# Loop-count registers for the attention pairs and the expert tiles are made on demand instead of from hand-given ranges

A Trainium2 kernel in raw Bass, reviewed for correctness before it was run.

## The reference

~~~python
import numpy as np
import jax
import jax.numpy as jnp
def _softmax(x, axis=-1):
    return jax.nn.softmax(x, axis=axis)
def _gelu(x):
    return jax.nn.gelu(x, approximate=True)
def _silu(x):
    return jax.nn.silu(x)
def _sigmoid(x):
    return jax.nn.sigmoid(x)
def _layernorm(x, axis=-1, eps=1e-05):
    m = jnp.mean(x, axis=axis, keepdims=True)
    v = jnp.var(x, axis=axis, keepdims=True)
    return (x - m) / jnp.sqrt(v + eps)
def _scatter_add(tgt, idx, src, axis=0):
    return tgt.at[idx].add(src)
def _segment_sum(src, seg, n):
    return jax.ops.segment_sum(src, seg, n)
kernel_name = 'mk_prb_d1_jaxref_r8_8adad0'
def setup_inputs(seed: int=0):
    np.random.seed(seed)
    _w = jnp.asarray
    def _L0_attn_setup():
        import jax, jax.numpy as jnp
        import numpy as np
        D_MODEL = 256
        H = 16
        HKV = 4
        DS = 32
        DG = 32
        DV = 64
        B, T = (2, 512)
        MB = 64
        LW = 128
        ROPE_BASE = 10000.0
        NEG_INF = -1000000000.0
        def _rope(x, pos, base):
            d = x.shape[-1]
            inv_freq = 1.0 / base ** (jnp.arange(0, d, 2, dtype=jnp.float32) / d)
            ang = pos.astype(jnp.float32)[:, None] * inv_freq
            cos, sin = (jnp.cos(ang), jnp.sin(ang))
            x1, x2 = jnp.split(x, 2, axis=-1)
            return jnp.concatenate([x1 * cos - x2 * sin, x2 * cos + x1 * sin], axis=-1)
        key = jax.random.key(seed)
        ks = jax.random.split(key, 8)
        w = lambda k, sh: jax.random.normal(k, sh, jnp.float32) * 0.02
        return {'x': jax.random.normal(ks[0], (B, T, D_MODEL), jnp.float32), 'Wq_sem': w(ks[1], (D_MODEL, H * DS)), 'Wk_sem': w(ks[2], (D_MODEL, HKV * DS)), 'Wq_geo': w(ks[3], (D_MODEL, H * DG)), 'Wk_geo': w(ks[4], (D_MODEL, HKV * DG)), 'Wv': w(ks[5], (D_MODEL, HKV * DV)), 'Wo': w(ks[6], (H * DV, D_MODEL)), 'logit_scale': jnp.zeros((H,), jnp.float32)}
    _L0_attn_in = _L0_attn_setup()
    def _L0_ffn_setup():
        import jax, jax.numpy as jnp
        import numpy as np
        TOP_K = 4
        NUM_EXPERTS = 16
        key = jax.random.key(seed)
        ks = jax.random.split(key, 6)
        B, S, H, I, E = (2, 128, 256, 224, NUM_EXPERTS)
        return {'x': jax.random.normal(ks[0], (B, S, H), dtype=jnp.float32), 'router_w': jax.random.normal(ks[1], (E, H), dtype=jnp.float32) * 0.02, 'expert_bias': jnp.zeros((E,), dtype=jnp.float32), 'gate_proj': jax.random.normal(ks[2], (E, H, I), dtype=jnp.float32) * 0.02, 'up_proj': jax.random.normal(ks[3], (E, H, I), dtype=jnp.float32) * 0.02, 'down_proj': jax.random.normal(ks[4], (E, I, H), dtype=jnp.float32) * 0.02}
    _L0_ffn_in = _L0_ffn_setup()
    _d = {'L0_attn_x': _L0_attn_in['x'], 'L0_attn_Wq_sem': _L0_attn_in['Wq_sem'], 'L0_attn_Wk_sem': _L0_attn_in['Wk_sem'], 'L0_attn_Wq_geo': _L0_attn_in['Wq_geo'], 'L0_attn_Wk_geo': _L0_attn_in['Wk_geo'], 'L0_attn_Wv': _L0_attn_in['Wv'], 'L0_attn_Wo': _L0_attn_in['Wo'], 'L0_attn_logit_scale': _L0_attn_in['logit_scale'], 'L0_ffn_router_w': _L0_ffn_in['router_w'], 'L0_ffn_expert_bias': _L0_ffn_in['expert_bias'], 'L0_ffn_gate_proj': _L0_ffn_in['gate_proj'], 'L0_ffn_up_proj': _L0_ffn_in['up_proj'], 'L0_ffn_down_proj': _L0_ffn_in['down_proj']}
    _x0 = _d['L0_attn_x']
    _d['L0_attn_x'] = jax.random.normal(jax.random.fold_in(jax.random.key(seed), 1), (2, 1024, 256), dtype=_x0.dtype)
    del _x0
    return _d
def reference(L0_attn_x, L0_attn_Wq_sem, L0_attn_Wk_sem, L0_attn_Wq_geo, L0_attn_Wk_geo, L0_attn_Wv, L0_attn_Wo, L0_attn_logit_scale, L0_ffn_router_w, L0_ffn_expert_bias, L0_ffn_gate_proj, L0_ffn_up_proj, L0_ffn_down_proj):
    def _L0_attn_ref(x, Wq_sem, Wk_sem, Wq_geo, Wk_geo, Wv, Wo, logit_scale):
        import jax, jax.numpy as jnp
        import numpy as np
        D_MODEL = 256
        H = 16
        HKV = 4
        DS = 32
        DG = 32
        DV = 64
        B, T = (2, 512)
        MB = 64
        LW = 128
        ROPE_BASE = 10000.0
        NEG_INF = -1000000000.0
        def _rope(x, pos, base):
            d = x.shape[-1]
            inv_freq = 1.0 / base ** (jnp.arange(0, d, 2, dtype=jnp.float32) / d)
            ang = pos.astype(jnp.float32)[:, None] * inv_freq
            cos, sin = (jnp.cos(ang), jnp.sin(ang))
            x1, x2 = jnp.split(x, 2, axis=-1)
            return jnp.concatenate([x1 * cos - x2 * sin, x2 * cos + x1 * sin], axis=-1)
        Bq, Tq = (x.shape[0], x.shape[1])
        split = lambda y, h, d: y.reshape(Bq, Tq, h, d).transpose(0, 2, 1, 3)
        q_sem = split(x @ Wq_sem, H, DS)
        k_sem = split(x @ Wk_sem, HKV, DS)
        q_geo = split(x @ Wq_geo, H, DG)
        k_geo = split(x @ Wk_geo, HKV, DG)
        v = split(x @ Wv, HKV, DV)
        pos = jnp.arange(Tq)
        q_geo = _rope(q_geo, pos, ROPE_BASE)
        k_geo = _rope(k_geo, pos, ROPE_BASE)
        remote = Tq - LW
        nblk = remote // MB
        pool = lambda a: jnp.concatenate([a[:, :, :remote].reshape(Bq, HKV, nblk, MB, a.shape[-1]).mean(axis=3), a[:, :, remote:]], axis=2)
        k_sem2, k_geo2, v2 = (pool(k_sem), pool(k_geo), pool(v))
        k_pos = jnp.concatenate([jnp.arange(nblk) * MB + (MB - 1), jnp.arange(remote, Tq)])
        rep = lambda a: jnp.repeat(a, H // HKV, axis=1)
        k_sem2, k_geo2, v2 = (rep(k_sem2), rep(k_geo2), rep(v2))
        scores = jnp.einsum('bhqd,bhkd->bhqk', q_sem, k_sem2) * (1.0 / jnp.sqrt(float(DS))) + jnp.einsum('bhqd,bhkd->bhqk', q_geo, k_geo2) * (1.0 / jnp.sqrt(float(DG)))
        scores = scores * jnp.exp(logit_scale)[None, :, None, None]
        mask = k_pos[None, :] <= pos[:, None]
        scores = jnp.where(mask[None, None], scores, NEG_INF)
        probs = jax.nn.softmax(scores, axis=-1)
        out = jnp.einsum('bhqk,bhkd->bhqd', probs, v2)
        out = out.transpose(0, 2, 1, 3).reshape(Bq, Tq, H * DV)
        return out @ Wo
    def _L0_ffn_ref(x, router_w, expert_bias, gate_proj, up_proj, down_proj):
        import jax, jax.numpy as jnp
        import numpy as np
        TOP_K = 4
        NUM_EXPERTS = 16
        logits = jnp.einsum('bsh,eh->bse', x, router_w) + expert_bias
        scores = jax.nn.softmax(logits, axis=-1)
        top_w, top_idx = jax.lax.top_k(scores, TOP_K)
        top_w = top_w / jnp.sum(top_w, axis=-1, keepdims=True)
        g = jnp.einsum('bsh,khe->bske', x, gate_proj)
        u = jnp.einsum('bsh,khe->bske', x, up_proj)
        act = jax.nn.silu(g) * u
        out = jnp.einsum('bske,keh->bskh', act, down_proj)
        sel = jnp.take_along_axis(out, top_idx[..., None], axis=2)
        return jnp.sum(sel * top_w[..., None], axis=2)
    x = L0_attn_x
    xn = _layernorm(x, axis=-1)
    x = x + _L0_attn_ref(xn, L0_attn_Wq_sem, L0_attn_Wk_sem, L0_attn_Wq_geo, L0_attn_Wk_geo, L0_attn_Wv, L0_attn_Wo, L0_attn_logit_scale) + _L0_ffn_ref(xn, L0_ffn_router_w, L0_ffn_expert_bias, L0_ffn_gate_proj, L0_ffn_up_proj, L0_ffn_down_proj)
    return x
_drawn_inputs = setup_inputs
def setup_inputs(seed=0):
    import zlib
    import numpy as np
    out = dict(_drawn_inputs(seed))
    spreads = {'L0_attn_logit_scale': (0.0, 0.8), 'L0_ffn_expert_bias': (0.0, 0.8)}
    factors = {'L0_attn_Wq_sem': 8.0,
     'L0_attn_Wk_sem': 8.0,
     'L0_attn_Wq_geo': 8.0,
     'L0_attn_Wk_geo': 8.0,
     'L0_attn_Wv': 4.061,
     'L0_attn_Wo': 4.108,
     'L0_ffn_router_w': 8.0,
     'L0_ffn_gate_proj': 7.07,
     'L0_ffn_up_proj': 6.986,
     'L0_ffn_down_proj': 6.98}
    for name, (base, spread) in spreads.items():
        noise = np.random.default_rng([zlib.crc32(name.encode()), seed]).standard_normal(out[name].shape)
        drawn = base * np.exp(spread * noise) if base else spread * noise
        out[name] = jnp.asarray(drawn.astype(out[name].dtype))
    for name, factor in factors.items():
        out[name] = (out[name] * factor).astype(out[name].dtype)
    return out
~~~

## The kernel before

This version passed the check below.

Parts that the change does not touch are left out, as marked.

~~~python
from contextlib import ExitStack
import concourse.bass as bass
from concourse import mybir
F32 = mybir.dt.float32
F32R = mybir.dt.float32r
BF16 = mybir.dt.bfloat16
I32 = mybir.dt.int32
U32 = mybir.dt.uint32
ALU = mybir.AluOpType
ACT = mybir.ActivationFunctionType
AX = mybir.AxisListType
P = 128
NB, T, D = 2, 1024, 256
N = NB * T
TB = T // P
NT = N // P
DC = D // P
H, HKV, DS, DV = 16, 4, 32, 64
RH = DS // 2
G = H // HKV
KD = HKV * DS
MB, LW = 64, 128
NBLK = (T - LW) // MB
NKEY = NBLK + LW
HK = H * NBLK
HALF = HK // 2
E, K, I = 16, 4, 224
IH = I // 2
NS = N * K // P + E - 1
NROW = N * K
EPS = 1e-5
NEG = -1e9
SCALE = 1.0 / float(DS) ** 0.5
DMA = 16
WGU, WDN = DC * 2 * I, 2 * D
WHL = WGU + WDN
REMOTE = TB - 1
EARLY = E - 2 * (REMOTE - 1)
GROUPS, GT = 4, 4
UNITS = NB * HKV
CHUNK = NT * K // UNITS
# ... lines 42 to 47 left out
CK, NCK = columns(("ident", P), ("cos", TB * RH), ("sin", TB * DS), ("hide", TB * NBLK), ("any", TB), ("more", TB), ("even", TB))
CA, NCA = columns(("below", P), ("pool", 2), ("iota_e", E), ("iota_j", NS), ("iota_p", P), ("column", NT * K), ("row", 1), ("trash", NS),
                  ("pad_row", 1), ("carry", E * NT))
CC, NCC = columns(("heads", H), ("pair", 2), ("quad", G), ("hide_l", NKEY), ("copies", HKV * P))
def build(nc, x, wq_sem, wk_sem, wq_geo, wk_geo, wv, wo, logit_scale, router_w, expert_bias, gate, up, down,
# ... lines 53 to 55 left out
    xn_d = nc.dram_tensor("xn_rows", (N + P, D), F32, kind="Internal").ap()
    part_d = nc.dram_tensor("attended_rows", (N, D), F32, kind="Internal").ap()
    y_d = nc.dram_tensor("expert_rows", (NROW + NS * P, D), F32, kind="Internal").ap()
    ds = bass.ds
    ctx = ExitStack()
    with ctx:
        base = (nc.sbuf_base + 63) // 64 * 64
        class Region:
            def __init__(self, start, size):
                self.start, self.at, self.end = start, start, start + size
            def take(self, name, shape, dtype=F32):
# ... lines 67 to 73 left out
                return t
        class Spans:
            def __init__(self, *regions):
                self.regions = regions
            def room(self, size):
# ... lines 79 to 88 left out
        KEEP, ATT = 3808, 16384
        LOOP = 229368 // 32 * 32 - base - E * 2 * WHL * 4 - KEEP - ATT
        ctx.enter_context(nc.sbuf_tensor("arena", [P, (229368 - base) // 128 * 32], F32))
# ... lines 92 to 142 left out
        S_SIZE = 26112
# ... lines 144 to 220 left out
        bank = [ctx.enter_context(nc.psum_tensor(f"bank{n}", [P, 512], F32)) for n in range(8)]
# ... lines 222 to 227 left out
        def sem(name):
            return ctx.enter_context(nc.semaphore(name))
# ... lines 230 to 239 left out
        pair_ready, pair_used = sem("pair_ready"), sem("pair_used")
        inverse_done, lists_ready = sem("inverse_done"), sem("lists_ready")
        kv_in, q_in, hscale_ready, lscale_ready = sem("kv_in"), sem("q_in"), sem("hscale_ready"), sem("lscale_ready")
        wqT_done, rep_done, rep_kept, wv_done = sem("wqT_done"), sem("rep_done"), sem("rep_kept"), sem("wv_done")
        wqT_ready, wrep_ready = sem("wqT_ready"), sem("wrep_ready")
        diagonals_ready = sem("diagonals_ready")
        set_done, set_kept = sem("set_done"), sem("set_kept")
        l_q, l_qs, l_qsT, l_rope, l_qt, l_qT = (sem("l_" + n) for n in ("q_done", "qs_done", "qsT_ready", "roped", "q_turned", "qT_ready"))
        l_read = sem("l_s_read")
        l_s, l_max, l_ex, l_p, l_t, l_pT, l_pv, l_osb = (
            sem("l_" + n) for n in ("s_done", "max_ready", "exp_ready", "p_ready", "turned", "pT_ready", "pv_done", "o_ready"))
        l_ot, l_oT, l_pt, l_prT, l_o = (sem("l_" + n) for n in ("o_turned", "oT_ready", "p_turned", "prT_ready", "all_done"))
        lx_in = sem("lx_in")
        xc_in, xr_in = several("xc_in"), several("xr_in")
        c_xt, c_xT, c_q, c_rope, c_qt, c_qT, c_s, c_d, c_ex, c_p, c_pt, c_pT, c_o, c_out, c_stored, c_rot, c_masked, c_max = (
            several("c_" + n) for n in ("x_turned", "xT_ready", "q_done", "roped", "q_turned", "qT_ready", "s_done", "d_ready", "exp_ready",
                                        "p_ready", "p_turned", "pT_ready", "o_done", "out_ready", "out_stored", "rotated", "masked", "max_ready"))
        c_sum, c_all, c_rec = sem("c_sum_ready"), sem("c_all_ready"), sem("c_rec_ready")
        gathered, scattered = several("gathered", 4), several("scattered", 4)
        in_idx, out_idx, x_turned, xh_ready, xl_ready, gu_done, sg_ready = (
            sem(n) for n in ("in_idx", "out_idx", "x_turned", "xh_ready", "xl_ready", "gu_done", "sg_ready"))
        av_ready, av_turned, ah_ready, al_ready, y_done, y_ready = (
            sem(n) for n in ("av_ready", "av_turned", "ah_ready", "al_ready", "y_done", "y_ready"))
        part_in, yv_in, total_ready, t_link, out_stored = sem("part_in"), several("yv_in", 4), several("total_ready", 4), several("t_link"), sem("out_stored")
        block = ctx.enter_context(nc.Block())
        L_BANKS = (1, 2, 3, 5)
        def rows(dram, t, n=1):
            return dram[ds(t * P, n * P), :]
        def of_expert(w, e):
            width = WGU if w in (wgu, wgu_h, wgu_l) else WDN
            return w[:, ds(e * width, width)]
        def load_expert(eng, e, arrived):
            gate_v = gate.rearrange("e (c p) n -> p e c n", p=P)
            up_v = up.rearrange("e (c p) n -> p e c n", p=P)
            down_v = down.rearrange("e (c p) n -> p e c n", p=IH)
            gu = of_expert(wgu, e).rearrange("p (c n) -> p c n", c=DC)
            dn = of_expert(wdn, e).rearrange("p (c n) -> p c n", c=2)
            eng.dma_start(gu[:, :, 0:I], gate_v[:, ds(e, 1), :, :].rearrange("p o c n -> p (o c) n")).then_inc(arrived, DMA)
            eng.dma_start(gu[:, :, I:2 * I], up_v[:, ds(e, 1), :, :].rearrange("p o c n -> p (o c) n")).then_inc(arrived, DMA)
            eng.dma_start(dn, down_v[:, ds(e, 1), :, :].rearrange("p o c n -> p (o c) n")).then_inc(arrived, DMA)
        class Pair:
            def __init__(self, i, off=0, counts=None):
                self.i, self.off, self.counts = i, off, counts
            @property
            def number(self):
                return self.i + self.off
            @property
            def par(self):
                return self.off % 2
            @property
            def first(self):
                return self.counts is None and self.off == 0
            def more(self, k):
                return Pair(self.i, self.off + k, self.counts)
            @property
            def exists(self):
                return self.counts is not None or 0 <= self.off < REMOTE
            def count(self, k):
                return self.counts[self.off + k] if self.counts else self.off + k
        def pairs(eng, body, lo, hi):
            body(Pair(0, 0))
            with eng.Fori(0, (REMOTE - 3) // 2) as r:
                counts = {v: eng.to_reg(2 * r + v) for v in range(1 + lo, 3 + hi)}
                for off in (1, 2):
                    body(Pair(2 * r, off, counts))
            for off in range(REMOTE - 2, REMOTE):
                body(Pair(0, off))
        ROUND = 8
        class Tile:
            def __init__(self, i, r, counts=None):
                self.i, self.r, self.counts = i, r, counts
            def __add__(self, d):
                return Tile(self.i, self.r + d, self.counts)
            @property
            def exists(self):
                return self.r >= 0 and (self.counts is not None or self.r < NS)
            @property
            def number(self):
                return self.i * ROUND + self.r
            @property
            def place(self):
                return self.r % 4
            @property
            def par(self):
                return self.r % 2
            @property
            def done(self):
                return self.counts[0][self.r + 1] if self.counts else self.r + 1
            def first_there(self):
                return self.counts is None and self.r < 4
            def dmas(self, more=0):
                lap = self.r // 4 + more
                return self.counts[1][lap] if self.counts else lap * DMA
        def steps(eng, step, rounds, tiles, laps):
            for r in range(-2, ROUND + 1):
                step(Tile(0, r))
            with eng.Fori(1, rounds) as i:
                counts = ({v: eng.to_reg(ROUND * i + v) for v in range(tiles[0], tiles[1] + ROUND)},
                          {v: eng.to_reg((ROUND // 4 * i + v) * DMA) for v in laps})
                for r in range(1, ROUND + 1):
                    step(Tile(i, r, counts))
            for r in range(ROUND * rounds + 1, NS + 1):
                step(Tile(0, r))
        @block.sync
        def _(sp):
            x_v = x.rearrange("b (t p) d -> p b t d", p=P)
            for q in range(GROUPS):
                for b in range(NB):
                    sp.dma_start(x_all[:, 2 * q:2 * q + 2, b, :], x_v[:, b, 2 * q:2 * q + 2, :]).then_inc(x_in[q], DMA)
            by_chunk = lambda w: w.rearrange("(c p) n -> p c n", p=P)
            sp.dma_start(rw[:, :], router_w).then_inc(const_in, DMA)
            sp.dma_start(ck[:, :], const_k).then_inc(const_in, DMA)
            sp.dma_start(wkr[:, :, 0:KD], by_chunk(wk_geo)).then_inc(const_in, DMA)
            sp.dma_start(ca[:, :], const_a).then_inc(const_in, DMA)
            sp.dma_start(wks[:, :, :], by_chunk(wk_sem)).then_inc(kv_in, DMA)
            sp.dma_start(wv_s[:, :, :], by_chunk(wv)).then_inc(kv_in, DMA)
            sp.dma_start(lscale[:, :], logit_scale.rearrange("(a h) -> a h", a=1).to_broadcast([P, H])).then_inc(kv_in, DMA)
            sp.dma_start(cc[:, :], const_c).then_inc(kv_in, DMA)
            sp.dma_start(ebias[:, :], expert_bias.rearrange("(a e) -> a e", a=1).to_broadcast([P, E])).then_inc(kv_in, DMA)
            sp.dma_start(wqs[:, :, :], by_chunk(wq_sem)).then_inc(q_in, DMA)
            sp.dma_start(wqg[:, :, :], by_chunk(wq_geo)).then_inc(q_in, DMA)
            sp.dma_start(wo_s[:, :, :], wo.rearrange("(c p) n -> p c n", p=P)).then_inc(q_in, DMA)
            sp.wait_ge(zeros_ready, 1)
            sp.dma_start(xn_d[N:N + P, :], zero[:, :]).then_inc(zero_stored, DMA)
            for q in range(GROUPS):
                sp.wait_ge(xn_ready, GT * (q + 1))
                sp.dma_start(xn_d[q * GT * P:(q + 1) * GT * P, :].rearrange("(s p) d -> p s d", p=P), xnb[q % 2][:, :, :]).then_inc(xn_stored[q % 2], DMA)
            for u in range(NB):
                sp.dma_start(xr[u][:, :], rows(x_rows, u * TB + REMOTE)).then_inc(lx_in, DMA)
            with sp.Fori(0, EARLY) as e:
                load_expert(sp, e, w_early)
            for u in range(NB):
                sp.wait_ge(c_out[u], 1)
                sp.dma_start(part_d[(2 * REMOTE + u) * P:(2 * REMOTE + u + 1) * P, :], xr[u][:, :]).then_inc(c_stored[u], DMA)
            def load_normalised(i, n=None):
                for u in range(NB):
                    if n is not None:
                        sp.wait_ge(c_xt[u], n)
                    sp.dma_start(xc[u][:, :], rows(xn_d, 2 * i + u)).then_inc(xc_in[u], DMA)
# ... lines 379 to 427 left out
        def _(gp):
# ... lines 429 to 438 left out
            AHEAD = 6
# ... lines 440 to 452 left out
            LAPS = (NS - AHEAD) // 4
            with gp.Fori(0, LAPS) as i:
                count = [gp.to_reg(4 * i + v) for v in range(1, AHEAD + 5)]
                for r in range(4):
                    gather((r + AHEAD) % 4, count[r + AHEAD], count[r + AHEAD - 4])
# ... lines 458 to 463 left out
        def _(act):
# ... lines 465 to 483 left out
            for b in range(NB):
                nc.scalar.copy(kgeo_t[:, b, 0:NBLK], bank[7][:, b * 2 * TB:b * 2 * TB + NBLK])
                nc.scalar.copy(kgeo_t[:, b, NBLK:NKEY], bank[7][:, (1 + b) * P:(2 + b) * P])
                nc.scalar.activation(x_keys[:, :, b, 0:NBLK], x_sum[:, b, :, 0:NBLK], ACT.Copy, scale=1.0 / MB)
                last = nc.scalar.copy(x_keys[:, :, b, NBLK:NKEY], xT[1][:, 2 + b, :, :])
            last.then_inc(keys_kept, 1)
# ... lines 490 to 496 left out
            for n in range(2 * HKV):
                g = n % HKV
                act.wait_ge(rep_done, n + 1)
                nc.scalar.activation((rep_s if n < HKV else rep_g)[:, g, :, :], bank[(5, 6, 2, 3)[n % 4]][:, 0:NB * NKEY].rearrange("p (b k) -> p b k", b=NB),
                                     ACT.Copy, scale=hscale[:, g:g + 1]).then_inc(rep_kept, 1)
            for b in range(NB):
                act.wait_ge(set_done, b + 1)
# ... lines 504 to 539 left out
                if n < EARLY:
                    split_high(n)
            l_keep(UNITS - 1)
            for u in range(NB):
                act.wait_ge(l_ot, u + 1)
                for m in range(2):
                    last = nc.scalar.copy(oT[u][:, 4 * m:4 * m + 4, :], bank[((1, 2), (3, 5))[u][m]][:, :].rearrange("p (h n) -> p h n", h=4))
                last.then_inc(l_oT, 1)
                act.wait_ge(l_pt, u + 1)
                nc.scalar.copy(prT[u][0:HALF, 0, :], bank[(6, 4)[u]][0:HALF, 0:P])
                nc.scalar.copy(prT[u][:, 1, :], bank[(6, 4)[u]][0:HALF + 1, P:D]).then_inc(l_prT, 1)
            def x_keep(u, t):
                act.wait_ge(c_xt[u], t.count(1))
                nc.scalar.copy(xcT[u][t.par][:, :, :], bank[u][:, 0:D].rearrange("p (c n) -> p c n", c=DC)).then_inc(c_xT[u], 1)
            def p_keep(u, t):
                act.wait_ge(c_pt[u], t.count(1))
                nc.scalar.copy(prT[u][0:HALF, 0, :], bank[u][0:HALF, D:D + P])
                nc.scalar.copy(prT[u][:, 1, :], bank[u][0:HALF + 1, D + P:2 * D]).then_inc(c_pT[u], 1)
            def attention_act(t):
                for u in range(NB):
                    act.wait_ge(c_qt[u], t.count(1))
                    nc.scalar.copy(qrT[u][:, :, :], bank[4 + u][:, :].rearrange("p (g n) -> p g n", g=HKV)).then_inc(c_qT[u], 1)
                pair_left = t.counts is not None or t.off < REMOTE - 1
                if pair_left:
                    act.wait_ge(w_late, (t.number + 1) * 6 * DMA)
                    split_high(EARLY + 2 * t.number)
                if not t.first:
                    for u in range(NB):
                        p_keep(u, t.more(-1))
                for u in range(NB):
                    act.wait_ge(c_d[u], t.count(1))
                    nc.scalar.activation(pr[u][:, 0:HK], pr[u][:, 0:HK], ACT.Exp).then_inc(c_ex[u], 1)
                    if u == 0 and pair_left:
                        split_high(EARLY + 1 + 2 * t.number)
                if t.more(2).exists:
                    for u in range(NB):
                        x_keep(u, t.more(2))
            for n in range(2):
                for u in range(NB):
                    x_keep(u, Pair(0, n))
            pairs(act, attention_act, 0, 3)
            for u in range(NB):
                p_keep(u, Pair(0, REMOTE - 1))
            def step(j):
                t = j + 2
                if t.exists:
                    act.wait_ge(x_turned, t.done)
                    nc.scalar.copy(xh[t.par][:, :, :], bank[t.par][:, 0:D].rearrange("p (c n) -> p c n", c=DC)).then_inc(xh_ready, 1)
                t = j + 1
                if t.exists:
                    act.wait_ge(gu_done, t.done)
                    nc.scalar.activation(sg[t.par][:, :], bank[2 + t.par][:, 0:I], ACT.Silu).then_inc(sg_ready, 1)
                t = j
                if t.exists:
                    act.wait_ge(av_turned, t.done)
                    nc.scalar.copy(ah[t.par][:, :, :], bank[4 + t.par][0:IH, 0:2 * P].rearrange("p (c n) -> p c n", c=2)).then_inc(ah_ready, 1)
                if j.counts is None and j.r == 0:
                    for u in range(NB):
                        act.wait_ge(c_stored[u], TB * DMA)
                t = j + -1
                if t.exists:
                    act.wait_ge(y_done, t.done)
                    if not t.first_there():
                        act.wait_ge(scattered[t.place], t.dmas())
                    nc.scalar.copy(ysb[t.place][:, :], bank[6 + t.par][:, 0:D]).then_inc(y_ready, 1)
            steps(act, step, (NS - 3) // ROUND, (1, 4), (0, 1))
            with act.Fori(0, NT // 4) as i:
                for s in range(4):
                    act.wait_ge(total_ready[s], i + 1)
                    act.dma_start(rows(out_rows, (s % 2) * TB + 2 * i + s // 2), total[:, :, :].rearrange("p t d -> p (t d)")[:, ds((4 * i + s) * D, D)]).then_inc(out_stored, DMA)
        @block.vector
        def _(dve):
            count = [0]
            def link(ins):
                count[0] += 1
                ins.then_inc(dve_step, 1)
                dve.wait_ge(dve_step, count[0])
            for q in range(GROUPS):
                dve.wait_ge(x_in[q], NB * DMA)
                for t in range(2 * q, 2 * q + 2):
                    for b in range(NB):
                        last = nc.vector.bn_stats(stats[:, NB * t + b, :], x_all[:, t, b, :])
            link(last)
            dve.wait_ge(rw_t, 1)
            nc.vector.tensor_copy(wkr[:, :, KD:KD + E], bank[6][:, 0:DC * E].rearrange("p (c n) -> p c n", c=DC)).then_inc(rwT_ready, 1)
            link(nc.vector.tensor_tensor(dif[:, :], stats[:, :, 1], stats[:, :, 4], ALU.subtract))
            nc.vector.tensor_tensor(mean[:, :], stats[:, :, 1], stats[:, :, 4], ALU.add)
            nc.vector.tensor_tensor(var[:, :], stats[:, :, 2], stats[:, :, 5], ALU.add)
            link(nc.vector.tensor_tensor(tmp[:, :], dif[:, :], dif[:, :], ALU.mult))
            link(nc.vector.tensor_scalar(var[:, :], var[:, :], 1.0 / D, EPS, ALU.mult, ALU.add))
            nc.vector.scalar_tensor_tensor(var[:, :], tmp[:, :], 0.25, var[:, :], ALU.mult, ALU.add).then_inc(var_ready, 1)
            link(nc.vector.tensor_scalar(mean[:, :], mean[:, :], 0.5, None, ALU.mult))
            dve.wait_ge(var_ready, 1)
            dve.wait_ge(std_ready, 1)
            link(nc.vector.reciprocal(rstd[:, :], tmp[:, :]))
            link(nc.vector.tensor_tensor(dif[:, :], rstd[:, :], rstd[:, :], ALU.mult))
            link(nc.vector.tensor_tensor(dif[:, :], dif[:, :], var[:, :], ALU.mult))
            link(nc.vector.tensor_scalar(dif[:, :], dif[:, :], -0.5, 1.5, ALU.mult, ALU.add))
            link(nc.vector.tensor_tensor(rstd[:, :], rstd[:, :], dif[:, :], ALU.mult))
            def normalise(q):
                h = q % 2
                if q >= 2:
                    dve.wait_ge(xn_turned, 2 * q - 2)
                    dve.wait_ge(xn_stored[h], DMA)
                for s in range(GT):
                    z = q * GT + s
# ... lines 646 to 858 left out
                dve.wait_ge(c_s[u], t.count(1))
                if not t.first:
                    dve.wait_ge(c_pt[u], t.count(0))
                nc.vector.scalar_tensor_tensor(
                    heads_of(pr[u]), bank[6 + u][:, 0:HK].rearrange("p (h k) -> p h k", h=H), any_key[:, ds(t.number, 1)],
                    hide[:, ds(t.number * NBLK, NBLK)].rearrange("p (o k) -> p o k", o=1).to_broadcast([P, H, NBLK]), ALU.mult, ALU.add).then_inc(c_masked[u], 1)
                dve.wait_ge(c_masked[u], t.count(1))
                nc.vector.tensor_reduce(smax[u][:, :], heads_of(pr[u]), axis=AX.X, op=ALU.max).then_inc(c_max[u], 1)
                nc.vector.tensor_copy(pr[u][:, HK:HK + 1], even[:, ds(t.number, 1)])
                dve.wait_ge(c_max[u], t.count(1))
                nc.vector.tensor_tensor(heads_of(pr[u]), heads_of(pr[u]), over_keys(smax[u][:, :]), ALU.subtract).then_inc(c_d[u], 1)
            def row_sum(u, t):
                dve.wait_ge(c_ex[u], t.count(1))
                nc.vector.tensor_reduce(ssum[:, u, :], heads_of(pr[u]), axis=AX.X, op=ALU.add).then_inc(c_sum, 1)
            def probabilities(t):
                dve.wait_ge(c_sum, 2 * t.number + 2)
                if t.first:
                    nc.vector.tensor_scalar(ssum[:, :, :], ssum[:, :, :], more[:, 0:1], None, ALU.add).then_inc(c_all, 1)
                    dve.wait_ge(c_all, 1)
                nc.vector.reciprocal(srec[:, :, :], ssum[:, :, :]).then_inc(c_rec, 1)
                dve.wait_ge(c_rec, t.count(1))
                for u in range(NB):
                    nc.vector.tensor_tensor(heads_of(pr[u]), heads_of(pr[u]), over_keys(srec[:, u, :]), ALU.mult).then_inc(c_p[u], 1)
            def attended(u, t):
                dve.wait_ge(c_o[u], t.count(1))
                dve.wait_ge(xr_in[u], (t.number + 1) * DMA)
                nc.vector.tensor_tensor(xr[u][:, :], bank[4 + u][:, 0:D], xr[u][:, :], ALU.add).then_inc(c_out[u], 1)
            def attention(t):
                for u in range(NB):
                    if t.more(1).exists:
                        rope(u, t.more(1))
                    shifted(u, t)
                row_sum(0, t)
                if not t.first:
                    for u in range(NB):
                        attended(u, t.more(-1))
                row_sum(1, t)
                probabilities(t)
            for u in range(NB):
                rope(u, Pair(0, 0))
            pairs(dve, attention, 0, 2)
            for u in range(NB):
                attended(u, Pair(0, REMOTE - 1))
            def rows_in(t):
                if not t.first_there():
                    dve.wait_ge(gathered[t.place], t.dmas())
                nc.vector.tensor_scalar(idx_in[t.place][:, :], tok_i[:, ds(t.number, 1)], 0.0, None, ALU.add).then_inc(in_idx, 1)
            def step(j):
                t = j + 2
                if t.exists:
                    dve.wait_ge(xh_ready, t.done)
                    nc.vector.tensor_tensor(xl[t.par][:, :, :], bank[t.par][:, 0:D].rearrange("p (c n) -> p c n", c=DC),
                                            xh[t.par][:, :, :].bitcast(F32), ALU.subtract).then_inc(xl_ready, 1)
                t = j + 6
                if t.exists:
                    rows_in(t)
                t = j + 1
                if t.exists:
                    dve.wait_ge(sg_ready, t.done)
                    nc.vector.tensor_tensor(av[t.par][:, :], bank[2 + t.par][:, I:2 * I], sg[t.par][:, :], ALU.mult).then_inc(av_ready, 1)
                t = j
                if t.exists:
                    dve.wait_ge(ah_ready, t.done)
                    nc.vector.tensor_tensor(al[t.par][:, :, :], bank[4 + t.par][0:IH, 0:2 * P].rearrange("p (c n) -> p c n", c=2),
                                            ah[t.par][:, :, :].bitcast(F32), ALU.subtract).then_inc(al_ready, 1)
                t = j + -1
                if t.exists:
                    if not t.first_there():
                        dve.wait_ge(scattered[t.place], t.dmas())
                    nc.vector.tensor_scalar(idx_out[t.place][:, :], dest_i[:, ds(t.number, 1)], 0.0, None, ALU.add).then_inc(out_idx, 1)
            for r in range(4):
                rows_in(Tile(0, r))
            steps(dve, step, (NS - 7) // ROUND, (2, 5), (0, 1, 2, 3))
            w_all = weight[:, :, :].rearrange("p t k -> p (t k)")
            dve.wait_ge(part_in, DMA)
            with dve.Fori(0, NT // 4) as i:
                for s0 in (0, 2):
                    for k in range(K):
                        for s in (s0, s0 + 1):
                            z = 4 * i + s
                            if k == 0:
                                dve.wait_ge(yv_in[s], (i + 1) * DMA)
                            else:
                                dve.wait_ge(t_link[s % 2], (2 * i + s // 2) * (K - 1) + k)
                            o = total[:, :, :].rearrange("p t d -> p (t d)")[:, ds(z * D, D)]
                            acc = part[:, :, :].rearrange("p t d -> p (t d)")[:, ds(z * D, D)] if k == 0 else o
                            ins = nc.vector.scalar_tensor_tensor(o, yv[s][:, k, :], w_all[:, ds(z * K + k, 1)], acc, ALU.mult, ALU.add)
                            ins.then_inc(t_link[s % 2] if k < K - 1 else total_ready[s], 1)
        @block.tensor
        def _(pe):
            def mm(o, lhsT, rhs, start, stop):
                return nc.tensor.matmul(o, lhsT, rhs, start=start, stop=stop)
            pe.wait_ge(const_in, 4 * DMA)
            for c in range(DC):
                last = nc.tensor.transpose(bank[6][:, c * E:(c + 1) * E], rw[:, c * P:(c + 1) * P], ident[0:E, 0:E])
            last.then_inc(rw_t, 1)
            pe.wait_ge(rwT_ready, 1)
            def turn(t):
                if t >= 3:
                    pe.wait_ge(xT_ready, t - 2)
                for b in range(NB):
                    pe.wait_ge(xn_ready, NB * t + b + 1)
                    for c in range(DC):
                        at = b * D + c * P
                        last = nc.tensor.transpose(bank[t % 3][:, at:at + P], xnb[t // 2 % 2][:, t % 2 * NB + b, c * P:(c + 1) * P], ident)
                last.then_inc(xn_turned, 1)
            def project(t):
                pe.wait_ge(xT_ready, t + 1)
                if t >= 4:
                    pe.wait_ge(rope_done, t - 3)
                for b in range(NB):
                    for c in range(DC):
                        last = mm(bank[3 + t % 4][:, b * (KD + E):(b + 1) * (KD + E)], xT[t // 2 % 2][:, t % 2 * NB + b, c, :], wkr[:, c, :], c == 0, c == DC - 1)
# ... lines 972 to 1147 left out
                    last = mm(bank[6 + u][:, g * G * NBLK:(g + 1) * G * NBLK], qrT[u][:, g, :], bd_g[:, u, g, :, :].rearrange("p h k -> p (h k)"),
                              False, g == HKV - 1)
                last.then_inc(c_s[u], 1)
            def p_turn(u, t):
                pe.wait_ge(c_p[u], t.count(1))
                if t.more(2).exists:
                    pe.wait_ge(c_xT[u], t.count(3))
                nc.tensor.transpose(bank[u][0:HALF, D:D + P], pr[u][:, 0:HALF], ident)
                nc.tensor.transpose(bank[u][0:HALF + 1, D + P:2 * D], pr[u][:, HALF:HK + 1], ident).then_inc(c_pt[u], 1)
            def attend(u, t):
                pe.wait_ge(c_pT[u], t.count(1))
                o = bank[4 + u][:, 0:D]
                mm(o, prT[u][0:HALF, 0, :], vw[0:HALF, u, 0, :], True, False)
                mm(o, prT[u][:, 1, :], vw[:, u, 1, :], False, True).then_inc(c_o[u], 1)
            def attention_pe(t):
                for u in range(NB):
                    q_turn(u, t)
                for u in range(NB):
                    if t.more(1).exists:
                        q_project(u, t.more(1))
                    score(u, t)
                    if u == 0 and not t.first:
                        for v in range(NB):
                            p_turn(v, t.more(-1))
                if not t.first:
                    for u in range(NB):
                        attend(u, t.more(-1))
                if t.more(2).exists:
                    for u in range(NB):
                        x_turn(u, t.more(2))
            pe.wait_ge(lists_ready, 1)
            pe.wait_ge(l_prT, NB)
            for u in range(NB):
                pe.wait_ge(c_out[u], 1)
            for u in range(NB):
                x_turn(u, Pair(0, 0))
            for u in range(NB):
                q_project(u, Pair(0, 0))
            for u in range(NB):
                x_turn(u, Pair(0, 1))
            pairs(pe, attention_pe, 0, 3)
            for u in range(NB):
                p_turn(u, Pair(0, REMOTE - 1))
            for u in range(NB):
                attend(u, Pair(0, REMOTE - 1))
            pe.wait_ge(w_lo, E)
            for u in range(NB):
                pe.wait_ge(c_out[u], TB)
            def three(o, hi, lo, w_hi_, w_lo_, e, width):
                for c in range(2):
                    cols = ds((e * 2 + c) * width, width)
                    mm(o, hi[:, c, :], w_hi_[:, cols], c == 0, False)
                    mm(o, hi[:, c, :], w_lo_[:, cols], False, False)
                    last = mm(o, lo[:, c, :], w_hi_[:, cols], False, c == 1)
                return last
            known = {}
            def expert(t):
                if t.counts is None or t.r < 2 or t.r not in known:
                    e = pe.value_load(te_i[0:1, ds(t.number, 1)], min_val=0, max_val=E - 1)
                    if t.counts is None:
                        return e
                    known[t.r] = e
                return known[t.r]
            def step(j):
                t = j + 2
                if t.exists:
                    pe.wait_ge(gathered[t.place], t.dmas(1))
                    for c in range(DC):
                        last = nc.tensor.transpose(bank[t.par][:, c * P:(c + 1) * P], xg[t.place][:, c * P:(c + 1) * P], ident)
                    last.then_inc(x_turned, 1)
                t = j + 1
                if t.exists:
                    e = expert(t)
                    pe.wait_ge(xl_ready, t.done)
                    three(bank[2 + t.par][:, 0:2 * I], xh[t.par], xl[t.par], wgu_h, wgu_l, e, 2 * I).then_inc(gu_done, 1)
                t = j
                if t.exists:
                    pe.wait_ge(av_ready, t.done)
                    for c in range(2):
                        last = nc.tensor.transpose(bank[4 + t.par][0:IH, c * P:(c + 1) * P], av[t.par][:, c * IH:(c + 1) * IH], ident)
                    last.then_inc(av_turned, 1)
                t = j + -1
                if t.exists:
                    e = expert(t)
                    pe.wait_ge(al_ready, t.done)
                    three(bank[6 + t.par][:, 0:D], ah[t.par], al[t.par], wdn_h, wdn_l, e, D).then_inc(y_done, 1)
            steps(pe, step, (NS - 3) // ROUND, (1, 4), (1, 2, 3))
def constants():
    import numpy as np
    f = np.float32
    p = np.arange(P)
    k, a, c = (np.zeros((P, n), f) for n in (NCK, NCA, NCC))
    def put(m, table, name, v):
        at, n = table[name]
        m[:, at:at + n] = np.asarray(v, f).reshape(P, n)
    inv = (1.0 / np.power(f(10000.0), np.arange(0, DS, 2, dtype=f) / f(DS))).astype(f)
    ang = (np.arange(T, dtype=f)[:, None] * inv).astype(f)
    cos, sin = np.cos(ang).astype(f), np.sin(ang).astype(f)
    tiles = lambda v: v.reshape(TB, P, -1).transpose(1, 0, 2)
    pos = np.arange(TB)[:, None] * P + p[None, :]
    see = (np.arange(NBLK) * MB + MB - 1)[None, None, :] <= pos[:, :, None]
    none = pos.T < MB - 1
    put(k, CK, "ident", np.eye(P))
    put(k, CK, "cos", tiles(cos))
    put(k, CK, "sin", tiles(np.concatenate([-sin, sin], 1)))
    put(k, CK, "hide", np.where(see, 0.0, NEG).transpose(1, 0, 2))
    put(k, CK, "any", ~none)
    put(k, CK, "more", none * LW)
    put(k, CK, "even", none / f(NKEY))
    put(a, CA, "below", p[:, None] < p[None, :])
    put(a, CA, "pool", np.stack([p < MB, p >= MB], 1) / f(MB))
    put(a, CA, "iota_e", np.tile(np.arange(E), (P, 1)))
    put(a, CA, "iota_j", np.tile(np.arange(NS), (P, 1)))
    put(a, CA, "iota_p", np.tile(p, (P, 1)))
    put(a, CA, "column", np.tile(np.arange(NT * K), (P, 1)))
    put(a, CA, "row", p + 1)
    put(a, CA, "trash", NROW + 1 + np.arange(NS)[None, :] * P + p[:, None])
    put(a, CA, "pad_row", N * K + p)
    put(a, CA, "carry", np.tile(np.arange(NT) > 0, (P, E)))
    put(c, CC, "heads", (p[:, None] // DS == np.arange(H)[None, :] % G) * f(SCALE))
    put(c, CC, "pair", p[:, None] // DV == np.arange(2)[None, :])
    put(c, CC, "quad", p[:, None] // DS == np.arange(G)[None, :])
    put(c, CC, "hide_l", np.concatenate([np.zeros((P, NBLK)), np.where(p[None, :] <= p[:, None], 0.0, NEG)], 1))
    put(c, CC, "copies", np.stack([p[:, None] == g * DS + p[None, :] % DS for g in range(HKV)], 1))
    return k, a, c
INPUTS = ["L0_attn_x", "L0_attn_Wq_sem", "L0_attn_Wk_sem", "L0_attn_Wq_geo", "L0_attn_Wk_geo", "L0_attn_Wv", "L0_attn_Wo",
          "L0_attn_logit_scale", "L0_ffn_router_w", "L0_ffn_expert_bias", "L0_ffn_gate_proj", "L0_ffn_up_proj", "L0_ffn_down_proj"]
def kernel(**inputs):
# ... lines 1276 to 1281 left out
    handles = [nc.dram_tensor(f"in_{name}", a.shape, mybir.dt.from_np(a.dtype), kind="ExternalInput").ap() for name, a in arrays.items()]
    out = nc.dram_tensor("out_rows", (NB, T, D), F32, kind="ExternalOutput").ap()
# ... lines 1284 to 1287 left out
~~~

## The change

The helpers `pairs` and `steps` roll the attention and expert pipelines into `Fori` loops, and their waits need semaphore targets that grow with the trip. Until now every caller passed the range of offsets for which registers had to be made. The new `Counts` dictionary makes a register the first time an offset is looked up and keeps it for the rest of the loop body. Callers no longer pass ranges, and registers that nobody uses are no longer made.

~~~diff
--- before.py
+++ after.py
@@ -276,8 +276,15 @@
             dn = of_expert(wdn, e).rearrange("p (c n) -> p c n", c=2)
             eng.dma_start(gu[:, :, 0:I], gate_v[:, ds(e, 1), :, :].rearrange("p o c n -> p (o c) n")).then_inc(arrived, DMA)
             eng.dma_start(gu[:, :, I:2 * I], up_v[:, ds(e, 1), :, :].rearrange("p o c n -> p (o c) n")).then_inc(arrived, DMA)
             eng.dma_start(dn, down_v[:, ds(e, 1), :, :].rearrange("p o c n -> p (o c) n")).then_inc(arrived, DMA)
+        class Counts(dict):
+            def __init__(self, eng, start, scale=1):
+                super().__init__()
+                self.eng, self.start, self.scale = eng, start, scale
+            def __missing__(self, v):
+                self[v] = self.eng.to_reg((self.start + v) * self.scale)
+                return self[v]
         class Pair:
             def __init__(self, i, off=0, counts=None):
                 self.i, self.off, self.counts = i, off, counts
             @property
@@ -295,12 +302,12 @@
             def exists(self):
                 return self.counts is not None or 0 <= self.off < REMOTE
             def count(self, k):
                 return self.counts[self.off + k] if self.counts else self.off + k
-        def pairs(eng, body, lo, hi):
+        def pairs(eng, body):
             body(Pair(0, 0))
             with eng.Fori(0, (REMOTE - 3) // 2) as r:
-                counts = {v: eng.to_reg(2 * r + v) for v in range(1 + lo, 3 + hi)}
+                counts = Counts(eng, 2 * r)
                 for off in (1, 2):
                     body(Pair(2 * r, off, counts))
             for off in range(REMOTE - 2, REMOTE):
                 body(Pair(0, off))
@@ -329,14 +336,13 @@
                 return self.counts is None and self.r < 4
             def dmas(self, more=0):
                 lap = self.r // 4 + more
                 return self.counts[1][lap] if self.counts else lap * DMA
-        def steps(eng, step, rounds, tiles, laps):
+        def steps(eng, step, rounds):
             for r in range(-2, ROUND + 1):
                 step(Tile(0, r))
             with eng.Fori(1, rounds) as i:
-                counts = ({v: eng.to_reg(ROUND * i + v) for v in range(tiles[0], tiles[1] + ROUND)},
-                          {v: eng.to_reg((ROUND // 4 * i + v) * DMA) for v in laps})
+                counts = Counts(eng, ROUND * i), Counts(eng, ROUND // 4 * i, DMA)
                 for r in range(1, ROUND + 1):
                     step(Tile(i, r, counts))
             for r in range(ROUND * rounds + 1, NS + 1):
                 step(Tile(0, r))
@@ -576,9 +582,9 @@
                         x_keep(u, t.more(2))
             for n in range(2):
                 for u in range(NB):
                     x_keep(u, Pair(0, n))
-            pairs(act, attention_act, 0, 3)
+            pairs(act, attention_act)
             for u in range(NB):
                 p_keep(u, Pair(0, REMOTE - 1))
             def step(j):
                 t = j + 2
@@ -601,9 +607,9 @@
                     act.wait_ge(y_done, t.done)
                     if not t.first_there():
                         act.wait_ge(scattered[t.place], t.dmas())
                     nc.scalar.copy(ysb[t.place][:, :], bank[6 + t.par][:, 0:D]).then_inc(y_ready, 1)
-            steps(act, step, (NS - 3) // ROUND, (1, 4), (0, 1))
+            steps(act, step, (NS - 3) // ROUND)
             with act.Fori(0, NT // 4) as i:
                 for s in range(4):
                     act.wait_ge(total_ready[s], i + 1)
                     act.dma_start(rows(out_rows, (s % 2) * TB + 2 * i + s // 2), total[:, :, :].rearrange("p t d -> p (t d)")[:, ds((4 * i + s) * D, D)]).then_inc(out_stored, DMA)
@@ -895,9 +901,9 @@
                 row_sum(1, t)
                 probabilities(t)
             for u in range(NB):
                 rope(u, Pair(0, 0))
-            pairs(dve, attention, 0, 2)
+            pairs(dve, attention)
             for u in range(NB):
                 attended(u, Pair(0, REMOTE - 1))
             def rows_in(t):
                 if not t.first_there():
@@ -927,9 +933,9 @@
                         dve.wait_ge(scattered[t.place], t.dmas())
                     nc.vector.tensor_scalar(idx_out[t.place][:, :], dest_i[:, ds(t.number, 1)], 0.0, None, ALU.add).then_inc(out_idx, 1)
             for r in range(4):
                 rows_in(Tile(0, r))
-            steps(dve, step, (NS - 7) // ROUND, (2, 5), (0, 1, 2, 3))
+            steps(dve, step, (NS - 7) // ROUND)
             w_all = weight[:, :, :].rearrange("p t k -> p (t k)")
             dve.wait_ge(part_in, DMA)
             with dve.Fori(0, NT // 4) as i:
                 for s0 in (0, 2):
@@ -1184,9 +1190,9 @@
             for u in range(NB):
                 q_project(u, Pair(0, 0))
             for u in range(NB):
                 x_turn(u, Pair(0, 1))
-            pairs(pe, attention_pe, 0, 3)
+            pairs(pe, attention_pe)
             for u in range(NB):
                 p_turn(u, Pair(0, REMOTE - 1))
             for u in range(NB):
                 attend(u, Pair(0, REMOTE - 1))
@@ -1230,9 +1236,9 @@
                 if t.exists:
                     e = expert(t)
                     pe.wait_ge(al_ready, t.done)
                     three(bank[6 + t.par][:, 0:D], ah[t.par], al[t.par], wdn_h, wdn_l, e, D).then_inc(y_done, 1)
-            steps(pe, step, (NS - 3) // ROUND, (1, 4), (1, 2, 3))
+            steps(pe, step, (NS - 3) // ROUND)
 def constants():
     import numpy as np
     f = np.float32
     p = np.arange(P)
~~~

## The check

The check is the build for the chip, then a run in the instruction-level simulator with its race detector on. The run must end, and the outputs must be finite and agree with the reference within bounds. The ways it can end:

A. it passes
B. a data race: two accesses to the same memory (SBUF, PSUM or DRAM) that nothing orders, a PSUM bank conflict among them
C. a semaphore race: a wait that different increments can meet, or an increment or clear that is not ordered with a wait and can change what the wait sees
D. deadlock or hang: instructions wait on each other for ever, whether the build finds the cycle, the simulator stops, or the run times out
E. NaN or inf turns up in an output or on the way
F. wrong values: finite, but they differ from the reference by more than the check allows
G. a read of memory that was never written or still holds another tile's data, or an access out of bounds
H. the build refuses the kernel: no space, an operand or instruction that the hardware rules do not allow, or a check of the builder such as low-precision accumulation
I. the chip stops the program with an error

## The review, before the run

**What changes.** No tile, bank, matmul or DMA is touched. Only the targets of waits inside the rolled loops can change, so the question is whether each `count`, `done` and `dmas` still gives the old value on every trip.

**Expert tiles.** `steps` now passes `counts = Counts(eng, ROUND * i), Counts(eng, ROUND // 4 * i, DMA)`. This is a tuple of two, so `if self.counts` in `Tile.done` and `Tile.dmas` is true even while both dictionaries are empty.
- The lookup `self.counts[0][self.r + 1]` reaches `__missing__` and gives `(8*i + v) * 1`.
- The lap lookup gives `(2*i + v) * 16`. Both equal the old formulas.
- Offsets outside the old ranges can no longer fail. Safe.

**Attention pairs, the place of least trust.** `pairs` passes a bare `Counts(eng, 2 * r)`, which subclasses `dict` and starts empty. `Pair.count` still reads `return self.counts[self.off + k] if self.counts else self.off + k`. An empty dictionary is false, so the branch without a register is taken. That branch never does a lookup, so `__missing__` never runs and the dictionary stays empty for the whole body. Before the change the dictionary was filled up front, so the same test was true. `exists` and `first` use `is None` and are unaffected.

Every `t.count(k)` in the loop body is therefore the plain number `off + k`. `REMOTE` is 7, so the loop has (7-3)//2 = 2 trips. Trip 0 handles pairs 1 and 2, and `off + k` happens to be right. Trip 1 handles pairs 3 and 4 but waits with the targets of pairs 1 and 2, two too low. The semaphores are not cleared, so those targets have already been reached.

**Working out trip 1.**
- ACT on pair 3 runs `act.wait_ge(c_qt[u], t.count(1))` with 2 instead of 4, having already waited for 3 on pair 2. It then copies `bank[4 + u]` into `qrT[u]`.
- The last thing ACT knows of PE is `x_keep(u, t.more(2))` of pair 2, `c_xt >= 5`. That is the end of `attention_pe` for pair 2, before `q_turn` of pair 3. The read of `bank[4 + u]` and PE's turn into that bank are unordered.
- DVE in `shifted` waits `c_s[u]` for 2 instead of 4 before reading `bank[6 + u]`, which PE is filling with scores of pair 3.
- DVE's own chain through `c_masked` and `c_max` is stale too. The Trainium skill's VectorE page says program order alone does not make a same-engine read after write safe.
- ACT's `Exp` waits `c_d[u]` for 2 while DVE rewrites `pr[u]` in place. `p_turn` and `attend` have the same weak targets.

Waits written with `t.number` (`w_late`, `xr_in`, `c_sum`) still grow. They follow other events and do not order the ACT read of `bank[4 + u]` against PE's turn of pair 3.

**Other outcomes.** Targets only became lower and the increments are unchanged, so no cycle is added. The tail pairs 5 and 6 use plain numbers that are right. Each of these counters is raised by one engine in order, so a semaphore ambiguity is unlikely. All buffers were written in trip 0, so an unwritten read is unlikely. Wrong values would follow, but the race detector should report the unordered accesses first. Constant wait targets are legal to the builder.

Shapes, dtypes, addresses and numerics are unchanged.

Chances: A 3%, B 85%, C 4%, D 1%, E 1%, F 4%, G 1%, H 1%, I 0%.

Forecast: B.

## The result

The version failed with a data race.

~~~text
RaceCondition: Single-core race (core 0)
READ(q1_0_78) without proper synchronization with prior op WRITE(q1_0_78) which is DVE instruction #397, but this READ is only synchronized with DVE instructions through #393.
Prior Instruction I-2159 : DVE TensorTensor wait:S[c_rotated0]>=4 out=[dt.float32@q1_0_78_set:[[512, 128], [1, 512]]] in=[dt.float32@q1_0_78_set:[[512, 128], [1, 512]], dt.float32@q2_80_set:[[512, 128], [1, 512]]] op=AluOpType.add  update:S[c_roped0]++1
Current Instruction I-3448 :  PE Matmult wait:S[c_out_ready0]>=1 out=[dt.float32@bank4_set:[[512, 128], [1, 128]]] in=[dt.float32@const_k_55_set:[[648, 128], [1, 128]], dt.float32@q1_0_78_set:[[512, 128], [1, 128]]] start_tensor_calc=True stop_tensor_calc=True is_transpose=True tile_size=(128, 128) tile_position=(0, 0) 
~~~

## The repair

A later version passed the same check. Against the failing version:

~~~diff
--- before.py
+++ after.py
@@ -272,23 +272,23 @@
             gate_v = gate.rearrange("e (c p) n -> p e c n", p=P)
             up_v = up.rearrange("e (c p) n -> p e c n", p=P)
             down_v = down.rearrange("e (c p) n -> p e c n", p=IH)
             gu = of_expert(wgu, e).rearrange("p (c n) -> p c n", c=DC)
             dn = of_expert(wdn, e).rearrange("p (c n) -> p c n", c=2)
             eng.dma_start(gu[:, :, 0:I], gate_v[:, ds(e, 1), :, :].rearrange("p o c n -> p (o c) n")).then_inc(arrived, DMA)
             eng.dma_start(gu[:, :, I:2 * I], up_v[:, ds(e, 1), :, :].rearrange("p o c n -> p (o c) n")).then_inc(arrived, DMA)
             eng.dma_start(dn, down_v[:, ds(e, 1), :, :].rearrange("p o c n -> p (o c) n")).then_inc(arrived, DMA)
         class Counts(dict):
-            def __init__(self, eng, start, scale=1):
+            def __init__(self, eng, a, i, dma=False):
                 super().__init__()
-                self.eng, self.start, self.scale = eng, start, scale
+                self.eng, self.a, self.i, self.dma = eng, a, i, dma
             def __missing__(self, v):
-                self[v] = self.eng.to_reg((self.start + v) * self.scale)
+                self[v] = self.eng.to_reg((self.a * self.i + v) * DMA if self.dma else self.a * self.i + v)
                 return self[v]
         class Pair:
             def __init__(self, i, off=0, counts=None):
                 self.i, self.off, self.counts = i, off, counts
             @property
             def number(self):
                 return self.i + self.off
             @property
             def par(self):
@@ -296,23 +296,23 @@
             @property
             def first(self):
                 return self.counts is None and self.off == 0
             def more(self, k):
                 return Pair(self.i, self.off + k, self.counts)
             @property
             def exists(self):
                 return self.counts is not None or 0 <= self.off < REMOTE
             def count(self, k):
-                return self.counts[self.off + k] if self.counts else self.off + k
+                return self.counts[self.off + k] if self.counts is not None else self.off + k
         def pairs(eng, body):
             body(Pair(0, 0))
             with eng.Fori(0, (REMOTE - 3) // 2) as r:
-                counts = Counts(eng, 2 * r)
+                counts = Counts(eng, 2, r)
                 for off in (1, 2):
                     body(Pair(2 * r, off, counts))
             for off in range(REMOTE - 2, REMOTE):
                 body(Pair(0, off))
         ROUND = 8
         class Tile:
             def __init__(self, i, r, counts=None):
                 self.i, self.r, self.counts = i, r, counts
             def __add__(self, d):
@@ -325,29 +325,29 @@
                 return self.i * ROUND + self.r
             @property
             def place(self):
                 return self.r % 4
             @property
             def par(self):
                 return self.r % 2
             @property
             def done(self):
-                return self.counts[0][self.r + 1] if self.counts else self.r + 1
+                return self.counts[0][self.r + 1] if self.counts is not None else self.r + 1
             def first_there(self):
                 return self.counts is None and self.r < 4
             def dmas(self, more=0):
                 lap = self.r // 4 + more
-                return self.counts[1][lap] if self.counts else lap * DMA
+                return self.counts[1][lap] if self.counts is not None else lap * DMA
         def steps(eng, step, rounds):
             for r in range(-2, ROUND + 1):
                 step(Tile(0, r))
             with eng.Fori(1, rounds) as i:
-                counts = Counts(eng, ROUND * i), Counts(eng, ROUND // 4 * i, DMA)
+                counts = Counts(eng, ROUND, i), Counts(eng, ROUND // 4, i, True)
                 for r in range(1, ROUND + 1):
                     step(Tile(i, r, counts))
             for r in range(ROUND * rounds + 1, NS + 1):
                 step(Tile(0, r))
         @block.sync
         def _(sp):
             x_v = x.rearrange("b (t p) d -> p b t d", p=P)
             for q in range(GROUPS):
                 for b in range(NB):
~~~

## Which parts matter

Each of these was run through the same check:

- only the part of the repair at lines 305 to 305 (from `return self.counts[self.off + k] if self.counts else self.off + k`) of the failing version: passed the check
- only the part of the repair at lines 309 to 309 (from `counts = Counts(eng, 2 * r)`) of the failing version: failed with a data race, as before
- only the part of the repair at lines 334 to 334 (from `return self.counts[0][self.r + 1] if self.counts else self.r + 1`) of the failing version: failed with a data race, as before
- only the part of the repair at lines 339 to 339 (from `return self.counts[1][lap] if self.counts else lap * DMA`) of the failing version: failed with a data race, as before

## Why

**The fault.** `pairs` used to fill a dictionary of registers before it ran the body. The new line `counts = Counts(eng, 2 * r)` makes a `dict` subclass that is empty until something is looked up.

`Pair.count` decides by truth: `return self.counts[self.off + k] if self.counts else self.off + k`. An empty dictionary is false, so the method returns the plain number. No lookup happens, `__missing__` is never called, and the dictionary stays empty. Every target in the loop that comes from `t.count(k)` is thus frozen at `off + k`.

`REMOTE` is 7, so the loop has (7-3)//2 = 2 trips. Trip 0 covers pairs 1 and 2, for which `off + k` is right. Trip 1 covers pairs 3 and 4, and each such target is two too low and already met.

**The message.** A DVE add writes `q1_0_78` with `wait:S[c_rotated0]>=4` and `update:S[c_roped0]++1`. A PE transpose reads that tensor into `bank4_set` with `wait:S[c_out_ready0]>=1`. The bodies of `rope` and `q_turn` are left out, but the old ranges fix the slots if both targets come from `count`:
- PE had keys 1 to 5 (`pairs(pe, attention_pe, 0, 3)`). A loop body that reaches key 1 does so at `off` 1 with k = 0, since k = -1 would have needed key 0.
- DVE had keys 1 to 4 (`pairs(dve, attention, 0, 2)`). Key 4 is `off` 2 with k = 2, which is `rope(u, t.more(1))` asking for `count(1)`.

On trip 0 the DVE slot ropes pair 3. On trip 1 the PE slot turns pair 3. PE should wait for a fourth `c_roped0`. With `count(1)` at `off` 1 it would wait for 2, which pair 1 had already supplied. Nothing then orders the read after the write.

The tail `only synchronized with DVE instructions through #393` fits. Before that turn, PE's latest DVE knowledge could be `c_p` of pair 1, from `p_turn(v, t.more(-1))` in pair 2. Those products end `attention` for pair 1, and the rope of pair 3 opens the next body, where #397 lies four instructions later. This numbering is an inference.

**The repair.** The runs decide it. Line 305 alone, with `if self.counts is not None`, passed. It lets the lookup happen, so the registers exist and the targets rise by two per trip. The missing order is restored, so this is a cure and not a silencing.

The other parts that were run alone failed as before:
- Line 309 only changes what is passed to `Counts` (run alone, the old constructor takes it as a start of 2 and a scale of `r`), and with line 305 unchanged nothing is looked up.
- Lines 334 and 339 test a tuple of two dictionaries. It is true even when both are empty, so `Tile` was never affected.

The rewritten `Counts` constructor was not listed as a run of its own. Line 305 passed without it, so it is not needed.

**Not settled.** The printed text does not show the exact waits in `q_turn` and `rope`. The checker stopped at the first race, so the other stale waits, on `bank[4 + u]`, `bank[6 + u]` and `pr[u]`, were not shown as races. Whether the outputs would have come out wrong was not run.

## On a chip

The fault would be real on a chip: PE could turn a `q1` tile that DVE had not finished and give wrong scores with no error, and the other stale waits could let two engines meet in one PSUM bank. This rests on the frozen targets in the code and on the Trainium skill's "Trainium Architecture — The Big Picture", which says the engines run in parallel, synchronize only through semaphores, and that unsynced access to the same memory is a real hazard. No run on a chip is shown.

## The review in hindsight

The review named both the cause and the letter. The deciding step was "An empty dictionary is false, so the branch without a register is taken", followed by putting numbers to the second trip: "two too low".

It also separated `Tile` from `Pair` correctly. "This is a tuple of two, so `if self.counts`" is true was borne out when line 305 alone passed with the tests in `Tile` left as they were.

The one miss is the place. The review worked out ACT's copy from `bank[4 + u]` against PE's turn. The tool first reported an earlier link in that chain, PE's turn reading `q1_0_78` after DVE's rope. The waits of `rope` and `q_turn` are left out, so this is no fault in the reading. The printed calls and semaphore names do suggest that `rope(u, t.more(1))` on DVE feeds `q_turn(u, t)` on PE in a later body, so this handover could have been listed among those at risk. The `bank[4 + u]` race itself was not run.

## What to carry to other kernels

When a table that was filled up front becomes one filled on demand, look for every test that uses its truth as a flag. An empty `dict` subclass is false, and a guard of that kind can keep it empty for ever; test `is not None` instead. After any change to how wait targets in a rolled loop are made, work out the targets of the second trip, because on the first trip a frozen target can equal the right one. Two helpers with the same guard can behave differently, as the tuple in `Tile` and the bare dictionary in `Pair` did here.
